# A change to a kernel

A Trainium2 kernel in Tile for eight cores. Each change is traced through the code before it is run; then its result is given, and at the end why.

## The inputs

From the reference program:

~~~python
kernel_name = 'mk_seq_preln_d1_jaxref_r8_572a75'
~~~

The reference program's inputs, by name, type and shape, before any split over the cores:

~~~text
L0_attn_x: bfloat16 [8, 1024, 128]
L0_attn_Wq: bfloat16 [1024, 128]
L0_attn_Wk: bfloat16 [1024, 128]
L0_attn_Wv: bfloat16 [1024, 128]
L0_attn_Wg: bfloat16 [8, 128]
L0_attn_bg: bfloat16 [8]
L0_attn_Wdl: bfloat16 [96, 128]
L0_attn_Lparam: bfloat16 [8, 12]
L0_attn_Wo: bfloat16 [128, 1024]
L0_attn_ln_g: bfloat16 [128]
L0_attn_ln_b: bfloat16 [128]
L0_ffn_Wg: bfloat16 [128, 8]
L0_ffn_bg: bfloat16 [8]
L0_ffn_We: bfloat16 [8, 128, 128]
L0_ffn_be: bfloat16 [8, 128]
~~~

## The kernel

This version passes the check below. Lines that stand in the diff are not repeated here, as marked.

~~~python
import contextlib
import ml_dtypes
import numpy as np
import concourse.bass as bass
import concourse.tile as tile
from concourse import mybir
BF = mybir.dt.bfloat16
F32 = mybir.dt.float32
I32 = mybir.dt.int32
AF = mybir.ActivationFunctionType
# ... lines 11 to 64 stand in the diff
    with contextlib.ExitStack() as ctx:
        cp = ctx.enter_context(tc.sbuf_pool(name="cp", bufs=1))
# ... lines 67 to 101 stand in the diff
        SY.dma_start(out=lnb[:], in_=g["attn_ln_b"].partition_broadcast(128))
        SY.dma_start(out=we[:], in_=g["ffn_We"].rearrange("e o i -> o e i"))
        wgf = cp.tile([128, 8], BF, name="wgf")
# ... lines 105 to 342 stand in the diff
            V.bn_stats(out=s2[:], in_=x1[:])
# ... lines 344 to 421 stand in the diff
~~~

## The check

Each version is built for the chip and then run in the instruction-level simulator with its race detector on. The run must end, and the outputs must be finite and agree with the reference within bounds. A version can fail by a data race, a semaphore race, a deadlock, NaN or inf, wrong values, a read of memory that it has not written, or a refusal by the build. The simulator fills memory that was never written with NaN and refuses most reads of bytes that still belong to an earlier tile. Tile gives a tile its slot at its first write; tiles of one tag take their slots in the order in which the code first writes them, while other ready work may be reordered; a deadlock over slots is found when the kernel is built. The race detector takes semaphore waits and drains, with what follows from them, as order. Queue order serves between TensorE's matmuls and transposes, except in the row-tile case below; on another engine it does not order a compute instruction's write after an earlier compute instruction's read, whatever the distance. It also counts as data races, when nothing orders them, two engines on one PSUM bank and 32-partition quadrant, reads included; two matmuls from different row tiles of one tiling mode into one bank and quadrant; and two Pool instructions in which different Q7 cores both read or both write the same 16 partitions, the cores being counted from each operand's start partition. A wait on an engine's compute instruction covers its earlier compute instructions. Most reads of SBUF or PSUM bytes last written under another tensor's name are refused, padding included.

## Change 1, to the kernel above

~~~diff
--- before.py
+++ after.py
@@ -11,54 +11,48 @@
 OP = mybir.AluOpType
 NB, H, D = 8, 8, 128
 EPS = 1e-5
-SKIP_LOG = -64.0
+SKIP_LOG = -32.0
 NEG = -30000.0
-TC, TW = 248, 376
-FC, FW = 696, 632
+PAD = 112
+TW = 136
+FC, FW = 640, 768
 def input_shard_spec():
     return {"L0_attn_x": (("core_a", "core_b", "hbm"), None, None)}
 def _level(d):
     return np.minimum(np.where(d <= 0, 0, np.floor(np.log2(np.maximum(d, 1))).astype(int) + 1), 10)
-def _toeplitz(c, w, levels):
+def _toeplitz(c, w, levels, limit=None):
     t = np.zeros((128, w), np.float32)
     v = np.arange(w)
     for tau in range(8):
         d = tau + c - v
         lv = _level(d)
-        for r in range(12):
-            if r < len(levels):
-                t[tau * 12 + r] = (lv == levels[r]) & (d >= 0)
-            elif r >= 9:
-                t[tau * 12 + r] = 1.0
-        t[120 + tau] = d < 0
+        for r, l in enumerate(levels):
+            t[tau * 12 + r] = (lv == l) & (d >= 0)
+        t[tau * 12 + 8] = d < 0 if limit is None else d <= limit + tau
+        t[tau * 12 + 9 : tau * 12 + 12] = 1.0
     return t
 def _consts():
     bf = ml_dtypes.bfloat16
     ident = np.eye(128, dtype=np.float32)
     cmat = ident - 1.0 / 128.0
     sel = np.zeros((128, 16), np.float32)
+    gn = np.zeros((128, 8, 16), np.float32)
     for k in range(3):
         for h in range(8):
-            sel[96 + k * 8 + h, h] = 1.0
-            sel[96 + k * 8 + h, 8 + h] = -1.0
-    cb = np.concatenate([ident, cmat, sel, _toeplitz(TC, TW, list(range(9)))], axis=1).astype(bf)
-    far = _toeplitz(FC, FW, [8, 9, 10]).astype(bf)
+            sel[72 + k * 8 + h, h] = 1.0
+            sel[72 + k * 8 + h, 8 + h] = -1.0
+            gn[72 + k * 8 + h, h] = -1.0
+    cb = np.concatenate([ident, cmat, sel, gn.reshape(128, 128), _toeplitz(120, TW, list(range(8)))], axis=1).astype(bf)
+    far = np.stack([_toeplitz(FC, FW, [7, 8, 9, 10], 112 + 8 * g2) for g2 in range(2)], axis=1).astype(bf)
     i = np.arange(128)
     tri = np.concatenate([-(i[:, None] <= i[None, :]).astype(np.float32), -np.ones((128, 128), np.float32)], axis=1)
-    rc = np.zeros((32, 8, 8, 128), np.float32)
-    for k in range(3):
-        for h in range(8):
-            rc[k * 8 + h, :, h, :] = -1.0
-    for tau in range(8):
-        rc[24 + tau, tau] = NEG
-    return cb, tri, rc.reshape(32, -1).astype(bf), far
+    return cb, tri, far
 def kernel(tc, ins, outs):
     nc = tc.nc
     V, S, P, TE, SY = nc.vector, nc.scalar, nc.gpsimd, nc.tensor, nc.sync
-    cb_np, tri_np, rc_np, far_np = _consts()
+    cb_np, tri_np, far_np = _consts()
     cb_d = nc.inline_tensor(cb_np, name="cst_bf")
     tri_d = nc.inline_tensor(tri_np, name="cst_tri")
-    rc_d = nc.inline_tensor(rc_np, name="cst_rows")
     far_d = nc.inline_tensor(far_np, name="cst_far")
     g = {k[3:]: v[tuple(slice(None) for _ in v.shape)] for k, v in ins.items()}
     out = outs[0][:, :, :]
@@ -67,35 +61,181 @@
         wk = ctx.enter_context(tc.sbuf_pool(name="wk", bufs=4))
         sm = ctx.enter_context(tc.sbuf_pool(name="sm", bufs=3))
         ps = ctx.enter_context(tc.psum_pool(name="ps", bufs=1))
-        BUFS = {"a": 3, "b": 2, "z": 1, "t": 2}
+        BUFS = {"u": 2, "s": 1, "z": 1, "p": 2, "t": 2}
         def pt(tag, shape, dt=F32):
             return ps.tile(shape, dt, tag=tag, bufs=BUFS[tag], name=tag)
-        S.preload_act_table_set("natural_log_exp_and_others")
         xr = cp.tile([128, NB, D], BF, name="xr")
         xv = g["attn_x"].rearrange("o (n p) d -> p (o n) d", p=128)
         SY.dma_start(out=xr[:, 0:4, :], in_=xv[:, 0:4, :])
+        cb = cp.tile([128, 400 + TW], BF, name="cb")
+        S.dma_start(out=cb[:], in_=cb_d[:, :])
         SY.dma_start(out=xr[:, 4:8, :], in_=xv[:, 4:8, :])
-        cb = cp.tile([128, 272 + TW], BF, name="cb")
-        S.dma_start(out=cb[:], in_=cb_d[:, :])
         wgd = cp.tile([104, D], BF, name="wgd")
         S.dma_start(out=wgd[0:8, :], in_=g["attn_Wg"])
         S.dma_start(out=wgd[8:104, :], in_=g["attn_Wdl"])
-        brow = cp.tile([1, 104], BF, name="brow")
-        S.dma_start(out=brow[:, 0:8], in_=g["attn_bg"].unsqueeze(0))
-        S.dma_start(out=brow[:, 8:104], in_=g["attn_Lparam"].rearrange("h l -> (h l)").unsqueeze(0))
+        brow = cp.tile([128, 104], BF, name="brow")
+        P.memset(brow[:], 0.0)
+        P.dma_start(out=brow[0:1, 0:8], in_=g["attn_bg"].unsqueeze(0))
+        P.dma_start(out=brow[0:1, 8:104], in_=g["attn_Lparam"].rearrange("h l -> (h l)").unsqueeze(0))
+        S.preload_act_table_set("natural_log_exp_and_others")
         wq = cp.tile([128, H, D], BF, name="wq")
         wkk = cp.tile([128, H, D], BF, name="wkk")
         wv = cp.tile([128, H, D], BF, name="wv")
         wo = cp.tile([128, H, D], BF, name="wo")
         we = cp.tile([128, 8, D], BF, name="we")
         tri = cp.tile([128, 256], F32, name="tri")
-        R = cp.tile([128, 8, H, 128], BF, name="R")
+        SY.dma_start(out=tri[:], in_=tri_d[:, :])
         SY.dma_start(out=wq[:], in_=g["attn_Wq"].rearrange("(h s) d -> s h d", s=128))
         SY.dma_start(out=wkk[:], in_=g["attn_Wk"].rearrange("(h s) d -> s h d", s=128))
-        SY.dma_start(out=tri[:], in_=tri_d[:, :])
-        SY.dma_start(out=R[96:128].rearrange("p t h n -> p (t h n)"), in_=rc_d[:, :])
         SY.dma_start(out=wo[:], in_=g["attn_Wo"].rearrange("o (h d) -> o h d", h=H))
         SY.dma_start(out=wv[:], in_=g["attn_Wv"].rearrange("(h s) d -> s h d", s=128))
+        ident, cmat = cb[:, 0:128], cb[:, 128:256]
+        sel, nsel = cb[:, 256:264], cb[:, 264:272]
+        gn = cb[:, 272:400]
+        toe = [cb[:, 408:536], cb[:, 400:528]]
+        ones = cp.tile([128, 128], BF, name="ones")
+        P.memset(ones[:], 1.0)
+        onef = cp.tile([8, 1], F32, name="onef")
+        P.memset(onef[:], 1.0)
+        C = cp.tile([128, NB, 12, H], BF, name="C")
+        P.memset(C[:, :, 8, :], NEG)
+        xTp = cp.tile([128, PAD + NB * D], BF, name="xTp")
+        P.memset(xTp[:, 0:PAD], 0.0)
+        CT = cp.tile([128, PAD + NB * D], BF, name="CT")
+        P.memset(CT[:, 0:PAD], 0.0)
+        P.memset(CT[96:128, PAD:], 0.0)
+        R = cp.tile([128, 8, H, 128], BF, name="R")
+        V.memset(R[:, 0:4], 0.0)
+        P.memset(R[:, 4:8], 0.0)
+        xn = cp.tile([128, NB, D], BF, name="xn")
+        xsh = [cp.tile([128, NB, D], BF, name=f"xsh{c}") for c in range(7)] + [xn]
+        for c in range(7):
+            P.memset(xsh[c][0 : 112 - 16 * c, 0, :], 0.0)
+        st = cp.tile([128, NB, 6], F32, name="st")
+        mv = cp.tile([128, NB, 2], F32, name="mv")
+        rs = cp.tile([128, NB], F32, name="rs")
+        wgT = cp.tile([128, 104], BF, name="wgT")
+        za = cp.tile([128, NB, 104], F32, name="za")
+        sp = cp.tile([128, NB, 104], F32, name="sp")
+        M = cp.tile([128, H, D], BF, name="M")
+        def stats(q):
+            for n in range(4 * q, 4 * q + 4):
+                V.bn_stats(out=st[:, n, :], in_=xr[:, n, :])
+            for n in range(4 * q, 4 * q + 4):
+                V.bn_aggr(out=mv[:, n, :], in_=st[:, n, :])
+            sl = slice(4 * q, 4 * q + 4)
+            S.activation(rs[:, sl], mv[:, sl, 1], AF.Ln, bias=EPS)
+            S.activation(rs[:, sl], rs[:, sl], AF.Exp, scale=-0.5)
+        def norm(q):
+            for n in range(4 * q, 4 * q + 4):
+                V.tensor_scalar(xn[:, n, :], xr[:, n, :], mv[:, n, 0:1], rs[:, n : n + 1], OP.subtract, OP.mult)
+            p = pt("s", [128, 4, D], BF)
+            for n in range(4):
+                TE.transpose(p[:, n, :], xn[:, 4 * q + n, :], ident)
+            V.tensor_copy(xTp[:, PAD + 512 * q : PAD + 512 * q + 512], p[:].rearrange("p n d -> p (n d)"))
+        def gates(q):
+            sl = slice(4 * q, 4 * q + 4)
+            p = pt("u", [128, 4, 104])
+            for n in range(4):
+                TE.matmul(
+                    p[:, n, :], xTp[:, PAD + 128 * (4 * q + n) : PAD + 128 * (4 * q + n + 1)], wgT[:],
+                    start=n == 0, stop=False, skip_group_check=True,
+                )
+            TE.matmul(
+                p[:], ones[:], brow[:].unsqueeze(1).to_broadcast([128, 4, 104]), start=False, stop=True, skip_group_check=True
+            )
+            S.activation(za[:, sl], p[:], AF.Abs)
+            S.activation(za[:, sl], za[:, sl], AF.Exp, scale=-1.0)
+            S.activation(za[:, sl], za[:, sl], AF.Ln, bias=1.0)
+            V.scalar_tensor_tensor(sp[:, sl], p[:], 0.0, za[:, sl], OP.max, OP.add)
+        def loglam(q):
+            sl = slice(4 * q, 4 * q + 4)
+            S.activation(
+                C[:, sl, 0:8, :].rearrange("p n l h -> p n h l"),
+                sp[:, sl, 8:104].rearrange("p n (h l) -> p n h l", h=H)[:, :, :, 0:8],
+                AF.Ln, bias=1e-18,
+            )
+        ra = cp.tile([128, NB, H], F32, name="ra")
+        def cums(q):
+            sl = slice(4 * q, 4 * q + 4)
+            pg = pt("t", [128, 4, H])
+            TE.matmul(pg[:], tri[:, 0:128], sp[:, sl, 0:8], start=True, stop=False, skip_group_check=True)
+            for m in range(4 * q + 3):
+                lo = max(m + 1, 4 * q)
+                TE.matmul(
+                    pg[:, lo - 4 * q : 4, :], tri[:, 128:256],
+                    sp[:, m : m + 1, 0:8].to_broadcast([128, 4 * q + 4 - lo, H]),
+                    start=False, stop=m == 4 * q + 2, skip_group_check=True,
+                )
+            V.tensor_copy(C[:, sl, 9, :], pg[:])
+            V.tensor_tensor(C[:, sl, 10, :], pg[:], C[:, sl, 9, :], OP.subtract)
+            V.tensor_tensor(ra[:, sl], pg[:], C[:, sl, 9, :], OP.subtract)
+            V.tensor_tensor(C[:, sl, 11, :], ra[:, sl], C[:, sl, 10, :], OP.subtract)
+        def rows(q, Csrc, CTd, CTpd, Rdst, engs, tag):
+            pc = pt(tag, [96, 4, 128], BF)
+            for n in range(4):
+                TE.transpose(pc[:, n, :], Csrc[:, 4 * q + n].rearrange("p r h -> p (r h)"), ident)
+            V.tensor_copy(
+                CTpd[:, :, 64 * q : 64 * q + 64].rearrange("p t (n g) -> p n g t", n=4),
+                pc[:].rearrange("p n (g t) -> p n g t", t=8),
+            )
+            if CTd is not None:
+                S.copy(CTd[0:96, PAD + 512 * q : PAD + 512 * q + 512], pc[:].rearrange("p n t -> p (n t)"))
+            for tau in range(8):
+                engs[tau % len(engs)].dma_start(
+                    out=Rdst[tau * 12 : (tau + 1) * 12, tau, :, 64 * q : 64 * q + 64], in_=CTpd[:, tau, 64 * q : 64 * q + 64]
+                )
+        CTp = cp.tile([96, 8, 128], BF, name="CTp")
+        def mm_h(dst, lhs, rhs, q, tag, scale=None):
+            p = pt(tag, [128, 4, 128])
+            for h in range(4):
+                TE.matmul(p[:, h, :], lhs[:, q * 4 + h, :], rhs(q * 4 + h), start=True, stop=True)
+            if scale is None:
+                S.copy(dst[:, q * 4 : q * 4 + 4, :], p[:])
+            else:
+                S.mul(dst[:, q * 4 : q * 4 + 4, :], p[:], scale)
+        def qproj(tb, name="Qp", bufs=3):
+            Qp = wk.tile([128, H, 128], BF, name=name, bufs=bufs)
+            for q in range(2):
+                p = pt("p", [128, 4, 128])
+                for h in range(4):
+                    TE.matmul(
+                        p[:, h, :], M[:, q * 4 + h, :], xTp[:, PAD + 128 * tb : PAD + 128 * (tb + 1)], start=True, stop=True
+                    )
+                S.copy(Qp[:, q * 4 : q * 4 + 4, :], p[:])
+            return Qp
+        stats(0)
+        pw_ = pt("t", [128, 104], BF)
+        TE.transpose(pw_[:], wgd[:], ident[0:104, 0:104])
+        S.copy(wgT[:], pw_[:])
+        norm(0)
+        gates(0)
+        stats(1)
+        loglam(0)
+        norm(1)
+        cums(0)
+        rows(0, C, CT, CTp, R, [SY, P, S, SY], "t")
+        for q in range(2):
+            mm_h(M, wq, lambda h: wkk[:, h, :], q, "p", float(1.0 / np.sqrt(128.0)))
+        gates(1)
+        loglam(1)
+        Qps = {0: qproj(0)}
+        cums(1)
+        rows(1, C, CT, CTp, R, [SY, P], "t")
+        for c in (0, 1, 2, 3, 4, 5, 6):
+            dl = 16 * (7 - c)
+            SY.dma_start(out=xsh[c][dl:128, 0:NB], in_=xn[0 : 128 - dl, 0:NB])
+            SY.dma_start(out=xsh[c][0:dl, 1:NB], in_=xn[128 - dl : 128, 0 : NB - 1])
+        pf = pt("t", [8, 56])
+        TE.matmul(pf[:], sel, CT[:, PAD + 128 : PAD + 1024 : 16], start=True, stop=False)
+        TE.matmul(pf[:], nsel, CT[:, PAD + 15 : PAD + 911 : 16], start=False, stop=True)
+        fl = sm.tile([8, 56], F32, name="fl")
+        fc = sm.tile([8, 1], F32, name="fc")
+        V.tensor_scalar(fl[:], pf[:], SKIP_LOG, 0.0, OP.is_gt, OP.add, accum_out=fc[:])
+        pf2 = pt("t", [1, 1])
+        TE.matmul(pf2[:], fc[:], onef[:], start=True, stop=True)
+        fi = sm.tile([1, 1], I32, name="fi")
+        V.tensor_copy(fi[:], pf2[:])
         lng = cp.tile([128, D], BF, name="lng")
         SY.dma_start(out=lng[:], in_=g["attn_ln_g"].partition_broadcast(128))
         lnb = cp.tile([128, D], BF, name="lnb")
@@ -105,238 +245,148 @@
         SY.dma_start(out=wgf[:], in_=g["ffn_Wg"])
         bgf = cp.tile([128, 8], BF, name="bgf")
         SY.dma_start(out=bgf[:], in_=g["ffn_bg"].partition_broadcast(128))
-        be = cp.tile([8, D], BF, name="be")
-        SY.dma_start(out=be[:], in_=g["ffn_be"])
-        ident, cmat = cb[:, 0:128], cb[:, 128:256]
-        sel, nsel = cb[96:120, 256:264], cb[96:120, 264:272]
-        toe = cb[:, 272 : 272 + TW]
-        P.memset(R[0:96, 0:4], 0.0)
-        V.memset(R[0:96, 4:8], 0.0)
-        C = cp.tile([128, NB, 16, H], BF, name="C")
-        P.memset(C[:, :, 15, :], 0.0)
-        one = cp.tile([1, 128], BF, name="one")
-        P.memset(one[:], 1.0)
-        onef = cp.tile([8, 1], F32, name="onef")
-        P.memset(onef[:], 1.0)
-        bro = cp.tile([1, 96], BF, name="bro")
-        P.tensor_copy(bro[:, 0:8], brow[:, 0:8])
-        P.tensor_copy(
-            bro[:, 8:96].rearrange("p (l h) -> p h l", h=H),
-            brow[:, 8:104].rearrange("p (h l) -> p h l", h=H)[:, :, 0:11],
-        )
-        def fill_toe(eng, L, src, c, off):
-            for gg in range(8):
-                v0 = c - off - 8 * gg
-                eng.tensor_copy(L[:, gg, :], src[:, v0 : v0 + 128])
-        L0 = [cp.tile([128, 8, 128], BF, name=f"L0_{i}") for i in range(3)]
-        L1 = [cp.tile([128, 8, 128], BF, name=f"L1_{i}") for i in range(3)]
-        L0z = cp.tile([128, 8, 128], BF, name="L0z")
-        L1z = cp.tile([128, 8, 128], BF, name="L1z")
-        st = cp.tile([128, NB, 6], F32, name="st")
-        mv = cp.tile([128, NB, 2], F32, name="mv")
-        rs = cp.tile([128, NB], F32, name="rs")
-        xn = cp.tile([128, NB, D], BF, name="xn")
-        xT = cp.tile([128, NB, D], BF, name="xT")
-        xTf = xT[:].rearrange("p n d -> p (n d)")
-        wgT = cp.tile([128, 96], BF, name="wgT")
-        pw_ = pt("t", [128, 104], BF)
-        TE.transpose(pw_[:], wgd[:], ident[0:104, 0:104])
-        S.copy(wgT[:, 0:8], pw_[:, 0:8])
-        S.copy(
-            wgT[:, 8:96].rearrange("p (l h) -> p h l", h=H),
-            pw_[:, 8:104].rearrange("p (h l) -> p h l", h=H)[:, :, 0:11],
-        )
-        pzz = []
-        for q in range(2):
-            p = pt("a", [128, 4, 96])
-            TE.matmul(p[:], one[:], bro[:].unsqueeze(1).to_broadcast([1, 4, 96]), start=True, stop=False, skip_group_check=True)
-            pzz.append(p)
-        za = cp.tile([128, NB, 96], F32, name="za")
-        sp = cp.tile([128, NB, 96], F32, name="sp")
-        for q in range(2):
-            sl = slice(4 * q, 4 * q + 4)
-            for n in range(4 * q, 4 * q + 4):
-                V.bn_stats(out=st[:, n, :], in_=xr[:, n, :])
-            for n in range(4 * q, 4 * q + 4):
-                V.bn_aggr(out=mv[:, n, :], in_=st[:, n, :])
-            S.activation(rs[:, sl], mv[:, sl, 1], AF.Ln, bias=EPS)
-            S.activation(rs[:, sl], rs[:, sl], AF.Exp, scale=-0.5)
-            for n in range(4 * q, 4 * q + 4):
-                V.tensor_scalar(xn[:, n, :], xr[:, n, :], mv[:, n, 0:1], rs[:, n : n + 1], OP.subtract, OP.mult)
-            p = pt("b", [128, 4, D], BF)
-            for n in range(4):
-                TE.transpose(p[:, n, :], xn[:, 4 * q + n, :], ident)
-            V.tensor_copy(xT[:, sl, :], p[:])
-            p = pzz[q]
-            for n in range(4):
-                TE.matmul(p[:, n, :], xT[:, 4 * q + n, :], wgT[:], start=False, stop=n == 3, skip_group_check=True)
-            S.activation(za[:, sl], p[:], AF.Abs)
-            S.activation(za[:, sl], za[:, sl], AF.Exp, scale=-1.0)
-            S.activation(za[:, sl], za[:, sl], AF.Ln, bias=1.0)
-            V.scalar_tensor_tensor(sp[:, sl], p[:], 0.0, za[:, sl], OP.max, OP.add)
-            S.activation(
-                C[:, sl, 0:9, :].rearrange("p n l h -> p n (l h)"), sp[:, sl, 8:80], AF.Ln, bias=1e-18
-            )
-        pg = pt("t", [128, NB, H])
-        TE.matmul(pg[:], tri[:, 0:128], sp[:, :, 0:8], start=True, stop=False, skip_group_check=True)
-        for m in range(NB - 1):
-            TE.matmul(
-                pg[:, m + 1 : NB, :], tri[:, 128:256],
-                sp[:, m : m + 1, 0:8].to_broadcast([128, NB - 1 - m, H]),
-                start=False, stop=m == NB - 2, skip_group_check=True,
-            )
-        ra = cp.tile([128, NB, H], F32, name="ra")
-        rb = cp.tile([128, NB, H], F32, name="rb")
-        V.tensor_copy(C[:, :, 9, :], pg[:])
-        V.tensor_tensor(ra[:], pg[:], C[:, :, 9, :], OP.subtract)
-        V.tensor_copy(C[:, :, 10, :], ra[:])
-        V.tensor_tensor(rb[:], ra[:], C[:, :, 10, :], OP.subtract)
-        V.tensor_copy(C[:, :, 11, :], rb[:])
-        V.tensor_copy(C[:, :, 12:15, :], C[:, :, 9:12, :])
-        def transposed_rows(Csrc, CT, CTp, Rdst, engs):
-            pc = pt("t", [128, NB, 128], BF)
-            for n in range(NB):
-                TE.transpose(pc[:, n, :], Csrc[:, n].rearrange("p r h -> p (r h)"), ident)
-            V.tensor_copy(
-                CTp[:].rearrange("p t (n g) -> p n g t", n=NB),
-                pc[:].rearrange("p n (g t) -> p n g t", t=8),
-            )
-            if CT is not None:
-                S.copy(CT[:], pc[:].rearrange("p n t -> p (n t)"))
-            for tau in range(8):
-                engs[tau % len(engs)].dma_start(
-                    out=Rdst[tau * 12 : (tau + 1) * 12, tau, :, :], in_=CTp[0:96, tau, :]
-                )
-        CT = cp.tile([128, 1024], BF, name="CT")
-        CTp = cp.tile([128, 8, 128], BF, name="CTp")
-        transposed_rows(C, CT, CTp, R, [SY, S, P])
-        pf = pt("t", [8, 12])
-        TE.matmul(pf[:], sel, CT[96:120, 256:1024:64], start=True, stop=False)
-        TE.matmul(pf[:], nsel, CT[96:120, 63:768:64], start=False, stop=True)
-        fl = sm.tile([8, 12], F32, name="fl")
-        fc = sm.tile([8, 1], F32, name="fc")
-        V.tensor_scalar(fl[:], pf[:], SKIP_LOG, 0.0, OP.is_gt, OP.add, accum_out=fc[:])
-        pf2 = pt("t", [1, 1])
-        TE.matmul(pf2[:], fc[:], onef[:], start=True, stop=True)
-        fi = sm.tile([1, 1], I32, name="fi")
-        V.tensor_copy(fi[:], pf2[:])
-        for i in range(3):
-            fill_toe(P, L0[i], toe, TC, 64)
-            if i == 0:
-                fill_toe(P, L0z, toe, TC, 0)
-                fill_toe(P, L1z, toe, TC, 128)
-            fill_toe(P, L1[i], toe, TC, 192)
-        xsh = cp.tile([128, NB - 1, D], BF, name="xsh")
-        SY.dma_start(out=xsh[0:64], in_=xn[64:128, 0 : NB - 1])
-        SY.dma_start(out=xsh[64:128], in_=xn[0:64, 1:NB])
-        M = cp.tile([128, H, D], BF, name="M")
-        for q in range(2):
-            p = pt("b", [128, 4, 128])
-            for h in range(4):
-                TE.matmul(p[:, h, :], wq[:, q * 4 + h, :], wkk[:, q * 4 + h, :], start=True, stop=True)
-            S.mul(M[:, q * 4 : q * 4 + 4, :], p[:], float(1.0 / np.sqrt(128.0)))
-        Qp = cp.tile([128, NB, H, 128], BF, name="Qp")
-        for q in range(2):
-            for h in range(H):
-                p = pt("b", [128, 4, 128])
-                TE.matmul(p[:], M[:, h, :], xT[:, q * 4 : q * 4 + 4, :], start=True, stop=True)
-                if h % 2:
-                    S.copy(Qp[:, q * 4 : q * 4 + 4, h, :], p[:])
-                else:
-                    V.tensor_copy(Qp[:, q * 4 : q * 4 + 4, h, :], p[:])
-        woT = cp.tile([128, H, D], BF, name="woT")
-        for q in range(2):
-            p = pt("b", [128, 4, D])
-            for h in range(4):
-                TE.matmul(p[:, h, :], wo[:, q * 4 + h, :], cmat, start=True, stop=True)
-            S.copy(woT[:, q * 4 : q * 4 + 4, :], p[:])
-        N_ = cp.tile([128, H, D], BF, name="N_")
-        for q in range(2):
-            p = pt("b", [128, 4, 128])
-            for h in range(4):
-                TE.matmul(p[:, h, :], wv[:, q * 4 + h, :], woT[:, q * 4 + h, :], start=True, stop=True)
-            S.copy(N_[:, q * 4 : q * 4 + 4, :], p[:])
-        weT = cp.tile([128, 8, D], BF, name="weT")
-        p = pt("b", [128, 8, D], BF)
-        for h in range(8):
-            TE.transpose(p[:, h, :], we[:, h, :], ident)
-        S.copy(weT[:], p[:])
-        xf = cp.tile([128, NB, D], F32, name="xf")
+        be = cp.tile([128, D], BF, name="be")
+        P.memset(be[:], 0.0)
+        SY.dma_start(out=be[0:8, :], in_=g["ffn_be"])
+        gts = [cp.tile([128, 128], BF, name=f"gt{i}") for i in range(3)]
+        for t_ in gts:
+            P.memset(t_[:], 0.0)
         xb = cp.tile([128, NB, D], F32, name="xb")
         for n in range(NB):
-            P.tensor_scalar(xf[:, n, :], xr[:, n, :], mv[:, n, 0:1], rs[:, n : n + 1], OP.subtract, OP.mult)
             P.tensor_tensor(xb[:, n, :], xr[:, n, :], lnb[:], OP.add)
+        xres = cp.tile([128, NB, D], BF, name="xres")
+        P.tensor_copy(xres[:], xn[:])
         outb = cp.tile([128, NB, D], BF, name="outb")
-        gath = [cp.tile([128, 8, 2, D], BF, name=f"gath{k}") for k in range(4)]
-        def window(j, s0, m, L, Rt, xs, pz, first, last, eng):
-            tb, hf = j // 2, j % 2
-            eng.tensor_copy(
-                L[96:120, :, 0:m], CT[96:120, s0 : s0 + m].unsqueeze(1).to_broadcast([24, 8, m])
+        PIECES = [(0, 1), (2, 3), (4, 5), (6,), (7,)]
+        gath = [cp.tile([128, 8, len(p), D], BF, name=f"gath{k}") for k, p in enumerate(PIECES)]
+        woT = cp.tile([128, H, D], BF, name="woT")
+        N_ = cp.tile([128, H, D], BF, name="N_")
+        weT = cp.tile([128, 8, D], BF, name="weT")
+        def wprep(k):
+            if k < 2:
+                mm_h(woT, wo, lambda h: cmat, k, "p")
+            elif k < 4:
+                mm_h(N_, wv, lambda h: woT[:, h, :], k - 2, "p")
+            else:
+                p = pt("p", [128, 8, D], BF)
+                for h in range(8):
+                    TE.transpose(p[:, h, :], we[:, h, :], ident)
+                S.copy(weT[:], p[:])
+        def win_u(i):
+            pw = pt("u", [128, 4, H, 16])
+            for g2 in range(2):
+                TE.matmul(
+                    pw[:, :, :, 8 * g2 : 8 * g2 + 8], toe[g2],
+                    R[:, :, :, 8 * i + g2 : 8 * i + 8 : 2].rearrange("p t h b -> p b h t"),
+                    start=g2 == 0, stop=False, skip_group_check=True,
+                )
+            for b in range(4):
+                k = 16 * (4 * i + b)
+                TE.matmul(
+                    pw[:, b].rearrange("p h t -> p (h t)"), CT[:, k : k + 128], gn, start=False, stop=b == 3, skip_group_check=True
+                )
+            W = wk.tile([128, 4, H, 16], BF, name="W", bufs=3)
+            S.activation(W[:], pw[:], AF.Exp)
+            return W
+        def win_s(i, W):
+            pss = pt("s", [128, 4, H, 16])
+            Qp = Qps[i // 2]
+            for b in range(4):
+                k = 16 * (4 * i + b)
+                c = 64 * (i % 2) + 16 * b
+                TE.matmul(
+                    pss[:, b], xTp[:, k : k + 128], Qp[:, :, c : c + 16], start=b == 0, stop=b == 3, skip_group_check=True
+                )
+            A = wk.tile([128, 4, H, 16], BF, name="A", bufs=3)
+            V.tensor_tensor(A[:], pss[:], W[:], OP.mult)
+            return A
+        def win_z(i, A, zs):
+            pz = pt("z", [128, H, 64])
+            for b in range(4):
+                k = 4 * i + b
+                TE.matmul(
+                    pz[:, :, 16 * b : 16 * b + 16], xsh[k % 8][:, k // 8, :], A[:, b],
+                    start=b == 0, stop=b == 3, skip_group_check=True,
+                )
+            S.copy(zs[:, :, 64 * (i % 2) : 64 * (i % 2) + 64], pz[:])
+        def far_path():
+            far = cp.tile([128, 2, FW], BF, name="far")
+            SY.dma_start(out=far[:], in_=far_d[:, :, :])
+            R2 = cp.tile([128, 8, H, 128], BF, name="R2")
+            V.memset(R2[:], 0.0)
+            C2 = cp.tile([128, NB, 12, H], BF, name="C2")
+            V.memset(C2[:], 0.0)
+            S.activation(
+                C2[:, :, 0:4, :].rearrange("p n l h -> p n h l"),
+                sp[:, :, 8:104].rearrange("p n (h l) -> p n h l", h=H)[:, :, :, 7:11],
+                AF.Ln, bias=1e-18,
             )
-            pw = pt("a", [128, H, 64])
-            for gg in range(8):
-                TE.matmul(
-                    pw[0:m, :, gg * 8 : gg * 8 + 8],
-                    L[:, gg, 0:m],
-                    Rt[:, :, :, j * 8 + gg].rearrange("p t h -> p h t"),
-                    start=gg == 0, stop=gg == 7, skip_group_check=True,
-                )
-            W = wk.tile([128, H, 64], BF, name="W", bufs=4)
-            S.activation(W[0:m], pw[0:m], AF.Exp)
-            pss = pt("b", [128, H, 64])
-            TE.matmul(pss[0:m], xTf[:, s0 : s0 + m], Qp[:, tb, :, hf * 64 : hf * 64 + 64], start=True, stop=True)
-            A = wk.tile([128, H, 64], BF, name="A", bufs=4)
-            V.tensor_tensor(A[0:m], pss[0:m], W[0:m], OP.mult)
-            TE.matmul(pz[:], xs, A[0:m], start=first, stop=last, skip_group_check=True)
-        flag = nc.values_load(fi[0:1, 0:1], min_val=0, max_val=96)
-        with tc.If(flag > 0):
-            far = cp.tile([128, FW], BF, name="far")
-            SY.dma_start(out=far[:], in_=far_d[:, :])
-            R2 = cp.tile([128, 8, H, 128], BF, name="R2")
-            SY.dma_start(out=R2[96:128].rearrange("p t h n -> p (t h n)"), in_=rc_d[:, :])
-            V.memset(R2[0:96], 0.0)
-            C2 = cp.tile([128, NB, 16, H], BF, name="C2")
-            V.memset(C2[:], 0.0)
-            S.activation(C2[:, :, 0:3, :].rearrange("p n l h -> p n (l h)"), sp[:, :, 72:96], AF.Ln, bias=1e-18)
-            V.tensor_copy(C2[:, :, 9:12, :], C[:, :, 9:12, :])
-            CTp2 = cp.tile([128, 8, 128], BF, name="CTp2")
-            transposed_rows(C2, None, CTp2, R2, [SY])
+            V.tensor_copy(C2[:, :, 8:12, :], C[:, :, 8:12, :])
+            CTp2 = cp.tile([96, 8, 128], BF, name="CTp2")
+            for q in range(2):
+                rows(q, C2, None, CTp2, R2, [SY], "t")
             zf = None
-            for j in range(4, 16):
-                tb, hf = j // 2, j % 2
-                lim = 64 * (j - 3)
+            for i in range(2, 16):
+                tb, hf = i // 2, i % 2
+                lim = 64 * (i - 1)
                 ks = list(range(0, lim, 128))
                 if hf == 0:
-                    zf = wk.tile([128, H, 128], BF, name="zs", bufs=2)
-                pz = pt("z", [128, H, 64])
+                    zf = wk.tile([128, H, 128], BF, name="zf", bufs=2)
+                    Qf = qproj(tb, "Qf", 2)
+                pz = pt("z", [128, 4, H, 16])
                 for s0 in ks:
                     m = min(128, lim - s0)
-                    Lf = wk.tile([128, 8, 128], BF, name="Lf", bufs=2)
-                    fill_toe(V, Lf, far, FC, min(64 * j - s0, 640))
-                    window(j, s0, m, Lf, R2, xn[0:m, s0 // 128, :], pz, s0 == 0, s0 == ks[-1], V)
-                S.copy(zf[:, :, hf * 64 : hf * 64 + 64], pz[:])
+                    pw = pt("u", [128, 4, H, 16])
+                    for gg in range(8):
+                        v0 = FC - min(64 * i + 8 * gg - s0, 640)
+                        TE.matmul(
+                            pw[0:m, gg // 2, :, 8 * (gg % 2) : 8 * (gg % 2) + 8], far[:, gg % 2, v0 : v0 + m],
+                            R2[:, :, :, 8 * i + gg].rearrange("p t h -> p h t"),
+                            start=gg == 0, stop=False, skip_group_check=True,
+                        )
+                    for b in range(4):
+                        TE.matmul(
+                            pw[0:m, b].rearrange("p h t -> p (h t)"), CT[:, PAD + s0 : PAD + s0 + m], gn,
+                            start=False, stop=b == 3, skip_group_check=True,
+                        )
+                    W = wk.tile([128, 4, H, 16], BF, name="W2", bufs=2)
+                    S.activation(W[0:m], pw[0:m], AF.Exp)
+                    pss = pt("s", [128, 4, H, 16])
+                    for b in range(4):
+                        c = 64 * hf + 16 * b
+                        TE.matmul(
+                            pss[0:m, b], xTp[:, PAD + s0 : PAD + s0 + m], Qf[:, :, c : c + 16],
+                            start=b == 0, stop=b == 3, skip_group_check=True,
+                        )
+                    A = wk.tile([128, 4, H, 16], BF, name="A2", bufs=2)
+                    V.tensor_tensor(A[0:m], pss[0:m], W[0:m], OP.mult)
+                    TE.matmul(pz[:], xn[0:m, s0 // 128, :], A[0:m], start=s0 == 0, stop=s0 == ks[-1], skip_group_check=True)
+                S.copy(
+                    zf[:, :, 64 * hf : 64 * hf + 64].rearrange("p h (b t) -> p b h t", b=4), pz[:]
+                )
                 if hf:
                     py = pt("t", [128, D])
                     for h in range(H):
                         TE.matmul(py[:], zf[:, h, :], N_[:, h, :], start=h == 0, stop=h == H - 1)
-                    V.tensor_tensor(xf[:, tb, :], xf[:, tb, :], py[:], OP.add)
+                    V.tensor_tensor(xres[:, tb, :], xn[:, tb, :], py[:], OP.add)
         def tail(tb, zs):
             py = pt("t", [128, D])
+            TE.matmul(py[:], ident, xres[:, tb, :], start=True, stop=False)
             for h in range(H):
-                TE.matmul(py[:], zs[:, h, :], N_[:, h, :], start=h == 0, stop=h == H - 1)
-            o1 = sm.tile([128, D], F32, name="o1")
-            V.tensor_tensor(o1[:], py[:], xf[:, tb, :], OP.add)
-            u = sm.tile([128, D], F32, name="u")
-            P.tensor_tensor(u[:], o1[:], lng[:], OP.mult)
+                TE.matmul(py[:], zs[:, h, :], N_[:, h, :], start=False, stop=h == H - 1)
             s1 = sm.tile([128, 6], F32, name="s1")
             m1 = sm.tile([128, 2], F32, name="m1")
             r1 = sm.tile([128, 1], F32, name="r1")
-            V.bn_stats(out=s1[:], in_=o1[:])
+            V.bn_stats(out=s1[:], in_=py[:])
             V.bn_aggr(out=m1[:], in_=s1[:])
             S.activation(r1[:], m1[:, 1:2], AF.Ln, bias=EPS)
             S.activation(r1[:], r1[:], AF.Exp, scale=-0.5)
+            yield
+            t1 = sm.tile([128, D], F32, name="t1")
+            V.scalar_tensor_tensor(t1[:], py[:], r1[:, 0:1], lng[:], OP.mult, OP.mult)
             x1 = sm.tile([128, D], F32, name="x1")
-            V.scalar_tensor_tensor(x1[:], u[:], r1[:, 0:1], xb[:, tb, :], OP.mult, OP.add)
+            P.tensor_tensor(x1[:], t1[:], xb[:, tb, :], OP.add)
+            yield
             s2 = sm.tile([128, 6], F32, name="s2")
             m2 = sm.tile([128, 2], F32, name="m2")
             r2 = sm.tile([128, 1], F32, name="r2")
@@ -344,78 +394,95 @@
             V.bn_aggr(out=m2[:], in_=s2[:])
             S.activation(r2[:], m2[:, 1:2], AF.Ln, bias=EPS)
             S.activation(r2[:], r2[:], AF.Exp, scale=-0.5)
+            yield
             x2 = sm.tile([128, D], BF, name="x2")
             V.tensor_scalar(x2[:], x1[:], m2[:, 0:1], r2[:, 0:1], OP.subtract, OP.mult)
             p2 = pt("t", [128, D], BF)
             TE.transpose(p2[:], x2[:], ident)
             x2T = sm.tile([128, D], BF, name="x2T")
             S.copy(x2T[:], p2[:])
+            yield
             pl = pt("t", [128, 8])
-            TE.matmul(pl[:], x2T[:], wgf[:], start=True, stop=True)
-            lg = sm.tile([128, 8], F32, name="lg")
-            V.tensor_tensor(lg[:], pl[:], bgf[:], OP.add)
+            TE.matmul(pl[:], ident, bgf[:], start=True, stop=False)
+            TE.matmul(pl[:], x2T[:], wgf[:], start=False, stop=True)
             m8 = sm.tile([128, 8], F32, name="m8")
-            V.max(out=m8[:], in_=lg[:])
-            nm = sm.tile([128, 1], F32, name="nm")
-            V.tensor_scalar(nm[:], m8[:, 0:1], -1.0, None, OP.mult)
+            V.max(out=m8[:], in_=pl[:])
+            dl = sm.tile([128, 8], F32, name="dl")
+            V.tensor_scalar(dl[:], pl[:], m8[:, 0:1], None, OP.subtract)
             ex = sm.tile([128, 8], F32, name="ex")
-            S.activation(ex[:], lg[:], AF.Exp, bias=nm[:, 0:1])
+            S.activation(ex[:], dl[:], AF.Exp)
+            yield
             eg = sm.tile([128, 8], F32, name="eg")
             gs = sm.tile([128, 1], F32, name="gs")
-            V.scalar_tensor_tensor(eg[:], lg[:], m8[:, 1:2], ex[:], OP.is_ge, OP.mult, accum_out=gs[:])
+            V.scalar_tensor_tensor(eg[:], pl[:], m8[:, 1:2], ex[:], OP.is_ge, OP.mult, accum_out=gs[:])
             gr = sm.tile([128, 1], F32, name="gr")
             V.reciprocal(gr[:], gs[:])
-            gt = sm.tile([128, 8], BF, name="gt")
-            V.tensor_scalar(gt[:], eg[:], gr[:, 0:1], None, OP.mult)
-            pgt = pt("t", [8, 128], BF)
+            gt = gts[tb % 3]
+            V.tensor_scalar(gt[:, 0:8], eg[:], gr[:, 0:1], None, OP.mult)
+            pgt = pt("t", [128, 128], BF)
             TE.transpose(pgt[:], gt[:], ident)
-            gT = sm.tile([8, 128], BF, name="gT")
+            gT = sm.tile([128, 128], BF, name="gT")
             S.copy(gT[:], pgt[:])
+            yield
             pr = sm.tile([128, 8, D], BF, name="pr")
             for q in range(2):
-                pp = pt("b", [128, 4, D])
+                pp = pt("p", [128, 4, D])
                 TE.matmul(pp[:], x2T[:], weT[:, q * 4 : q * 4 + 4, :], start=True, stop=True)
                 V.tensor_tensor(
                     pr[:, q * 4 : q * 4 + 4, :], pp[:],
                     gt[:, q * 4 : q * 4 + 4].unsqueeze(2).to_broadcast([128, 4, D]), OP.mult,
                 )
+                yield
             po = pt("t", [128, D])
             TE.matmul(po[:], gT[:], be[:], start=True, stop=False)
             for e in range(8):
                 TE.matmul(po[:], ident, pr[:, e, :], start=False, stop=e == 7)
             V.tensor_tensor(outb[:, tb, :], po[:], x1[:], OP.add)
-            if tb % 2 == 1:
-                k = tb // 2
-                with tc.collective(replica_groups=[list(range(8))], shared_outs=[gath[k][:]], sems=1) as cc:
-                    (recv,) = cc.sems
-                    cc.remote_dma_broadcast_einops(
-                        gath[k][:], outb[:, 2 * k : 2 * k + 2, :], remote_sem=recv, repeat="R p n f -> S p R n f"
-                    )
-                    cc.wait_inc(recv, 16, acquire=[gath[k][:]])
-                ov = out.rearrange("b (k n p) d -> k p b n d", k=4, p=128)
-                for b in range(8):
-                    SY.dma_start(out=ov[k, :, b], in_=gath[k][:, b])
-        pend = None
-        zs = None
-        for j in range(16):
-            tb, hf = j // 2, j % 2
-            if hf == 0:
-                zs = wk.tile([128, H, 128], BF, name="zs", bufs=2)
-            pz = pt("z", [128, H, 64])
-            if j == 0:
-                window(0, 0, 128, L0z, R, xn[:, 0, :], pz, True, True, P)
-            else:
-                xs = xn[:, (j - 1) // 2, :] if hf else xsh[:, (j - 2) // 2, :]
-                window(j, 64 * (j - 1), 128, L0[j % 3], R, xs, pz, True, j == 1, P)
-                if j == 2:
-                    window(2, 0, 64, L1z, R, xn[0:64, 0, :], pz, False, True, P)
-                elif j > 2:
-                    xs = xn[:, (j - 3) // 2, :] if hf else xsh[:, (j - 4) // 2, :]
-                    window(j, 64 * (j - 3), 128, L1[j % 3], R, xs, pz, False, True, P)
-            S.copy(zs[:, :, hf * 64 : hf * 64 + 64], pz[:])
-            if hf == 0 and pend is not None:
-                tail(*pend)
-                pend = None
-            if hf == 1:
-                pend = (tb, zs)
-        tail(*pend)
+            for k, piece in enumerate(PIECES):
+                if tb == piece[-1]:
+                    n0, n1 = piece[0], tb + 1
+                    with tc.collective(replica_groups=[list(range(8))], shared_outs=[gath[k][:]], sems=1) as cc:
+                        (recv,) = cc.sems
+                        cc.remote_dma_broadcast_einops(
+                            gath[k][:], outb[:, n0:n1, :], remote_sem=recv, repeat="R p n f -> S p R n f"
+                        )
+                        cc.wait_inc(recv, 16, acquire=[gath[k][:]])
+                    for n in piece:
+                        SY.dma_start(
+                            out=out[:, n * 128 : (n + 1) * 128, :].rearrange("b p d -> p b d"), in_=gath[k][:, :, n - n0, :]
+                        )
+        live = []
+        def slot():
+            for t_ in list(live):
+                if next(t_, "end") == "end":
+                    live.remove(t_)
+        zs, Ap = {}, None
+        for i in range(16):
+            tb = i // 2
+            if i % 2 == 0:
+                zs[tb] = wk.tile([128, H, 128], BF, name="zs", bufs=3)
+            W = win_u(i)
+            if i < 3:
+                wprep(2 * i)
+                if i < 2:
+                    wprep(2 * i + 1)
+            slot()
+            A = win_s(i, W)
+            slot()
+            if i > 0:
+                win_z(i - 1, Ap, zs[(i - 1) // 2])
+            Ap = A
+            if i % 2 == 0 and tb + 1 < NB:
+                Qps[tb + 1] = qproj(tb + 1)
+            if i == 2:
+                flag = nc.values_load(fi[0:1, 0:1], min_val=0, max_val=448)
+                with tc.If(flag > 0):
+                    far_path()
+            slot()
+            if i % 2 == 0 and i > 0:
+                live.append(tail(tb - 1, zs[tb - 1]))
+        win_z(15, Ap, zs[7])
+        slot()
+        live.append(tail(7, zs[7]))
+        while live:
+            slot()
~~~

### Trace

1. Hunks in order.
   - Constants: `SKIP_LOG` becomes -32, with new `PAD`, `TW`, `FC` and `FW`. `_toeplitz` gains a NEG row 8 and a limit, `gn` is added, and `rc` is dropped.
   - Setup: PSUM tags become u2, s1, z1, p2, t2. `cb` has 400+136 columns, `brow` is [128,104], and `xTp` and `CT` gain 112 pad columns. `xsh` becomes eight shifted views, `C` has 12 rows, and `R` has 128 rows.
   - Main part: `stats`, `norm`, `gates`, `loglam`, `cums` and `rows` run by halves. Windows become 16-query blocks of 128 keys.
   - `far_path` moves to i == 2. `tail` becomes a generator advanced by `slot()`. There are five collectives in place of four.

2. PSUM space. Tags give 2+1+1+2+2 = 8 banks. The largest tiles are [128,4,8,16] fp32 = 2048 bytes and [128,8,128] BF = 2048 bytes, so each fits one bank. The eight banks are exactly filled.

3. SBUF space. The `cp` tiles come to about 121 KB (`R` and `R2` 16 KB each, `gath` 16 KB, `xsh` 14 KB). `wk` adds about 28 KB and `sm` about 13 KB. Around 161 KB lies far below 208 KB.

4. Constant offsets. 128+128+16+128 = 400, then `toe = [cb[:, 408:536], cb[:, 400:528]]`. With c = 120, slice 0 has v = 8+j, so d = tau+112-j. The key is 16k-112+j and the query 16k+tau, so this agrees. Slice 1 gives tau+120-j for queries 8 later, which agrees too. The largest causal d is 127, level 7, so levels 0 to 7 suffice.

5. Row layout. `C` is [n,12,H], hence 96 rows r*8+h; r = 9..11 are rows 72..95, as in `sel` and `gn`. Is every row of `C` written before the transpose? Row 8 comes from `P.memset(C[:, :, 8, :], NEG)`, rows 0..7 from `loglam`, 9..11 from `cums`. `CT` rows 96..127 and the pad are memset, rows 0..95 are copied by `rows`. `R` is fully memset before its DMAs. No NaN enters a 128-row contraction.

6. `cums(1)`: m runs 0..6 and lo = max(m+1,4). For m = 0, pg[:,0:4] takes 4 copies; for m = 6, lo = 7, so pg[:,3:4] takes one copy. `start` is set only on the first matmul, which covers the whole tile. The difference operations read one PSUM operand each.

7. Accumulation in `win_u`. g2 = 0 starts and clears the bank's bits. g2 = 1 writes the other columns with clear bits and overwrites, as the Trainium skill states for a matmul without `first_mm`. The four `gn` matmuls then find set bits and add. `win_s` and `win_z` set `start` only at b = 0 and write disjoint columns after it. `gates` writes four column blocks and adds the bias row, whose other 127 rows are zeroed by `P.memset(brow[:], 0.0)`.

8. Window indices. i = 0, b = 0: k = 0, columns 0..127, 112 of them pad. Last: k = 63, columns 1008..1135, exactly the width 1136. `xsh[k % 8][:, k // 8]` must hold key 128n-16(7-c)+p. The DMA `xsh[c][dl:128, 0:NB]` from `xn[0 : 128 - dl]` and the shifted one from n-1 give that; rows 0..dl-1 of block 0 are memset to 112-16c = dl. Fully written. The R slice 8i+g2 to 8i+8 step 2 has 4 entries for either g2.

9. Far path. Keys with d <= 112+8*g2+tau are masked, so what stays is the complement of the near window. The top needed key for window i is 64i+48-113 = 64i-65, below lim = 64(i-1). i = 1 needs none. The largest v0+m is under 768. Capping at 640 leaves d >= 513, level 10. The flag count is 8*56 = 448, the declared maximum; the slices PAD+128..PAD+1024 and PAD+15..PAD+911 at step 16 both have 56 entries. `N_` is ready after `wprep(3)` at i = 1, before the If at i = 2.

10. Could interleaved tails deadlock on tag t (2 slots)? `tail(0)` is appended at the end of i = 2; three slots at i = 3 and three at i = 4 run its steps 1 to 6 before `tail(1)` is appended. Then old steps 7, 8, 9 pair with new steps 1, 2, 3. `py` is held over new 1 to 2, when the old one uses tag p; old step 9 takes `po` in t after `py` was read. At the end, `tail(6)` step 5 takes `pl`, `tail(7)` step 1 takes `py`. `tail(6)` step 6 reads `pl` in `eg` before first writing `pgt`. Never more than two are live, so no cycle.

11. Other slots. `zs[tb]` is made at i = 2tb, finished by `win_z` at 2tb+2, read at 2tb+3; the third tile after it comes at 2tb+6. `Qp` with 3 buffers has two live. `x1` lives over two tails at most, with 3 buffers. `gts[tb % 3]` keeps columns 8..127 zero because only 0:8 is rewritten, so `gT` rows 8 up are zero against zeroed `be` rows. At the If no PSUM tile awaits a later read.

12. Pool cores. `P.memset(CT[96:128, PAD:], 0.0)` starts at partition 96, so its cores 0 and 1 write partitions that cores 6 and 7 write in the neighbouring `P.memset(CT[:, 0:PAD], 0.0)`. Is that a race? The bytes differ, but the check names partitions. The Trainium skill says consecutive Pool instructions are no barrier between cores when a later one reads what another core wrote; here neither reads. No printed wait orders the pair. Tile generates the semaphores, and whether it adds one here is not visible, so the question stays open as a risk.

13. Tail arithmetic. `py` is `xres` plus attention, mean zero through `cmat` and normalised `xn`. t1 = py*r1*lng and `x1` adds `xb`, as before. Rounding the residual to BF costs about 2^-9 relative. `V.max` reads eight fp32 PSUM values, and `eg` compares the same `pl`. Each Vector operation has at most one PSUM tensor. Accumulator outputs are F32.

14. Collectives. Pieces end at tb 1, 3, 5, 6, 7; `outb[:, n0:n1]` matches `gath[k]` lengths 2, 2, 2, 1, 1. Each waits on its own semaphore for 16 before the DMAs out.

15. Weighing. Indices, coverage, slots and banks all close. The riskiest access is the two-slot t tag under interleaved tails, closed by `eg` reading `pl` before `pgt` is written. The Pool memset at partition 96 is the remaining doubt, a possible data race. The forecast is a pass.

Verdict before the run: it passes the check (chance of passing: 77 in 100).

### Result

The version passed the check.

## Why change 1 passed

A near version deadlocked:

~~~text
concourse.bass_interp.DeadlockException: Deadlock detected!
Tile Qp_547 (needed by I-508, BassTileConditionalBlock from kernel.py::479) is waiting for a slot of tag 'Qp' (without tag= or offset=, a tile's tag is its name) of pool 'wk' (bufs=3); only 2 of that tag's slots are held (by Qp_401, Qp_481), but this control-flow block can't start until as many are free as its body uses.
If the tiles on a line above must be live at the same time, raise bufs= for their tag or give some of them another tag.
Core 0, ins I-2031, InstMatmult from kernel.py::278 deadlocked waiting for instruction I-1997, InstMatmult from kernel.py::342 to start in instruction I-2031
[cut]
~~~

From that version to this one:

~~~diff
--- before.py
+++ after.py
@@ -195,6 +195,6 @@
             else:
                 S.mul(dst[:, q * 4 : q * 4 + 4, :], p[:], scale)
-        def qproj(tb):
-            Qp = wk.tile([128, H, 128], BF, name="Qp", bufs=3)
+        def qproj(tb, name="Qp", bufs=3):
+            Qp = wk.tile([128, H, 128], BF, name=name, bufs=bufs)
             for q in range(2):
                 p = pt("p", [128, 4, 128])
@@ -333,5 +333,5 @@
                 if hf == 0:
                     zf = wk.tile([128, H, 128], BF, name="zf", bufs=2)
-                    Qf = qproj(tb)
+                    Qf = qproj(tb, "Qf", 2)
                 pz = pt("z", [128, 4, H, 16])
                 for s0 in ks:
@@ -350,5 +350,5 @@
                             start=False, stop=b == 3, skip_group_check=True,
                         )
-                    W = wk.tile([128, 4, H, 16], BF, name="W", bufs=3)
+                    W = wk.tile([128, 4, H, 16], BF, name="W2", bufs=2)
                     S.activation(W[0:m], pw[0:m], AF.Exp)
                     pss = pt("s", [128, 4, H, 16])
@@ -359,5 +359,5 @@
                             start=b == 0, stop=b == 3, skip_group_check=True,
                         )
-                    A = wk.tile([128, 4, H, 16], BF, name="A", bufs=3)
+                    A = wk.tile([128, 4, H, 16], BF, name="A2", bufs=2)
                     V.tensor_tensor(A[0:m], pss[0:m], W[0:m], OP.mult)
                     TE.matmul(pz[:], xn[0:m, s0 // 128, :], A[0:m], start=s0 == 0, stop=s0 == ks[-1], skip_group_check=True)
~~~

The likeliest breaking point is the `tc.If(flag > 0)` around `far_path()` at i == 2. The near version's message states the deciding rule: a control-flow block "can't start until as many are free as its body uses".

Its body called `qproj(tb)` under tag `Qp`. The loop `range(2, 16)` calls it seven times, and by the message it uses more of the tag's three slots than were free: `Qp_401` and `Qp_481` held two, leaving one. They are likely `Qps[1]` and `Qps[2]`: `win_s(3, W)` reads `Qps[1]`, and `Qps[2]`, made just before the If, is read at i = 4 and 5. Those readers stand after the If and write PSUM tiles of tag `s`, which the body uses too and which are first written in code order, so the block waits for slots that only later code frees. Tile found this cycle, so there is no program and nothing reaches a chip.

Here `Qf = qproj(tb, "Qf", 2)` passes its own name through `name=name, bufs=bufs`. The body takes no `Qp` slot, and no `Qf` tile lives outside it. `name="A2", bufs=2` likely matters in the same way, because the `A` of i = 2 waits for `win_z(2, ...)` at i = 3. That case alone is not run.

The shared PSUM tags are safe at the If. Earlier tiles there have had their last reader written, and `live.append(tail(tb - 1, zs[tb - 1]))` comes after it, so no `py` is held.

The trace in hindsight. No step decided the real risk. Step 11 came nearest: "At the If no PSUM tile awaits a later read" is true, and its two live `Qp` tiles are right. It never asked which `wk` slots the body needs, and step 15 names tag t instead.

Step 3: "`wk` adds about 28 KB" is false. `Qp` 6, `W` 3, `A` 3, `zs` 6, `zf` 4, `Qf` 4, `W2` 2 and `A2` 2 make 30 KiB; the total still lies far below 208.

Step 6: "The difference operations read one PSUM operand each" is false. Two read `pg`; the one writing row 11 reads `ra` and `C`, so none.

Step 12's doubt over the two `CT` memsets is settled for the simulator, whose race detector accepted them; the chip is not run.

To carry over. When a conditional body is placed in the middle of a pipelined loop, compare for each tag the slots its body uses with those held by tiles still read after the block; a tag used only inside the body avoids the shared count.
